# A change to a kernel

A Trainium2 kernel in raw Bass. Each change is traced through the code before it is run; then its result is given, and at the end why.

## The inputs

From the reference program:

~~~python
kernel_name = 'mk_macaron_d1_jaxref_r4_02c34a'
~~~

The reference program's inputs, by name, type and shape:

~~~text
L0_attn_x: float32 [8, 512, 256]
L0_attn_Wq: float32 [256, 256]
L0_attn_Wk: float32 [256, 256]
L0_attn_Wv: float32 [256, 256]
L0_attn_Wb: float32 [256, 4]
L0_attn_qc_w: float32 [256, 4]
L0_attn_kc_w: float32 [256, 4]
L0_attn_vc_w: float32 [256, 4]
L0_attn_fir_s: float32 [4, 64, 3]
L0_attn_fir_l: float32 [4, 64, 31]
L0_attn_gW1: float32 [1280, 128]
L0_attn_gb1: float32 [128]
L0_attn_gW2: float32 [128, 4]
L0_attn_gb2: float32 [4]
L0_attn_temp: float32 [4]
L0_attn_eps_floor: float32 [4, 4]
L0_attn_onorm_w: float32 [64]
L0_attn_Wo: float32 [256, 256]
L0_ffn_w1: float32 [256, 1024]
L0_ffn_b1: float32 [1024]
L0_ffn_w2: float32 [1024, 256]
L0_ffn_b2: float32 [256]
~~~

## The kernel

This version passes the check below. Parts that the changes do not touch are left out, as marked.

~~~python
from contextlib import ExitStack
import concourse.bass as bass
from concourse import mybir
F32 = mybir.dt.float32
F32R = mybir.dt.float32r
ALU = mybir.AluOpType
ACT = mybir.ActivationFunctionType
AX = mybir.AxisListType
SEQS, T, C = 8, 512, 256
P = 128
TILES = T // P
HALVES = C // P
HEADS, D = 4, 64
HID = 1024
KT = HID // P
CHUNK = 32
CPT = P // CHUNK
UNITS = TILES * HEADS
BR = 4
CONV = 4
# ... lines 21 to 26 left out
def macaron_kernel(nc, x, Wq, Wk, Wv, Wb, qc_w, kc_w, vc_w, fir_s, fir_l, gW1, gb1, gW2, gb2,
                   temp, eps_floor, onorm_w, Wo, w1, b1, w2, b2, out):
    ctx = ExitStack()
    with ctx:
        def sb(name, shape, dt=F32):
            return ctx.enter_context(nc.sbuf_tensor(name, shape, dt))
        def sem(name):
            return ctx.enter_context(nc.semaphore(name))
# ... lines 35 to 38 left out
        ident = sb("ident", [P, P])
# ... lines 40 to 44 left out
        wqkv_hi, wqkv_lo = sb("wqkv_hi", [P, 3, HALVES, C], F32R), sb("wqkv_lo", [P, 3, HALVES, C], F32R)
        wo_hi, wo_lo = sb("wo_hi", [P, HALVES, C], F32R), sb("wo_lo", [P, HALVES, C], F32R)
        wh_hi, wh_lo = sb("wh_hi", [P, HALVES, P], F32R), sb("wh_lo", [P, HALVES, P], F32R)
# ... lines 48 to 58 stand in the diff
        floor_b = sb("floor_b", [P, HEADS, BR])
        onorm_col = sb("onorm_col", [P, 1])
        arena = sb("arena", [P, 8, TILES * C])
# ... lines 62 to 73 left out
        sq = arena[:, 5, :].rearrange("p (n t) -> p n t", n=2)
        sq_u = arena[:, 5, :].rearrange("p (u d) -> p u d", u=UNITS)
# ... lines 76 to 81 left out
        xt_hi, xt_lo = sb("xt_hi", [P, HALVES, T], F32R), sb("xt_lo", [P, HALVES, T], F32R)
# ... lines 83 to 89 left out
        qk_fm = sb("qk_fm", [P, HALVES, 2, T])
        v_fm = sb("v_fm", [P, HALVES, T])[:, :, :]
# ... lines 92 to 95 left out
        y_half = v_shift[0:D, 2:4, 32:WIDE]
        l_pair = v_shift[:, 4, 32:WIDE].rearrange("p (u j) -> p u j", j=CHUNK)
# ... lines 98 to 104 stand in the diff
        l_tok = sb("l_tok", [P, UNITS, CHUNK])
        at_tok = sb("at_tok", [P, UNITS, P])
# ... lines 107 to 111 left out
        ms_tok, mx_tok = sb("ms_tok", [P, UNITS + HEADS, BR]), sb("mx_tok", [P, UNITS + HEADS, BR])
        stat_fm = sb("stat_fm", [P, T])
# ... lines 114 to 124 left out
        def stat_row(n):
            return stat_rows[n // 8][:, n % 8, :]
# ... lines 127 to 136 stand in the diff
        emptied = [sem(f"emptied{n}") for n in range(8)]
        STATE = 7
        MERGE = [("y1", (5, 6)), ("x12", (0, 1)), ("t21", (7,)), ("y2", (5, 6)), ("xab", (0, 1))]
        RECUR = [("rec", (5, 6)), ("o", (0, 1) * TILES), ("state", (STATE,))]
        FFN_A = [("upa", (2, 3) + (2,) * (KT - 2)), ("outa", (3, 4))]
        STATS = [("dv_t", (3, 4, 0, 1)), ("gate", (7, 2, 5, 6))]
# ... lines 143 to 156 stand in the diff
        back = [MERGE, RECUR, STATS, STAT, LOGIT, MIX, FFN_C]
        both = [MERGE, RECUR, FFN_A, STATS, LN2, V, STAT, K, LOGIT, FIR, Q, MIX, V_T, FFN_C, L_OFF]
        ORDER = {"head": sum(front + [NEXT], first), "body": sum(both + [NEXT], []),
# ... lines 160 to 165 stand in the diff
                self.mode = mode
                self.i = None if mode == "head" else i
                self.j = 0 if mode == "head" else None if mode == "tail" else i + 1
# ... lines 169 to 187 left out
        def claim(pe, at, what, k=0):
            b, uses, _ = content(at, what, k)
            pe.wait_ge(emptied[b], uses)
            return BANKS[b], filled[b]
        def where(at, what, k=0):
            b, _, _ = content(at, what, k)
            return BANKS[b], filled[b]
        def arrive(eng, at, what, k=0):
            b, _, fills = content(at, what, k)
            eng.wait_ge(filled[b], fills)
            return BANKS[b], emptied[b]
        def copied(eng, at, what, k=0):
            b, uses, _ = content(at, what, k)
            eng.wait_ge(emptied[b], uses + 1)
# ... lines 202 to 223 left out
        silu_made = sem("silu_made")
        v_stored = sem("v_stored")
        v_shifted = sem("v_shifted")
        kq_squared = sem("kq_squared")
# ... lines 228 to 245 left out
        dl_made = sem("dl_made")
        stat_squared = sem("stat_squared")
# ... lines 248 to 253 stand in the diff
        exp_made = sem("exp_made")
        mix_made = sem("mix_made")
# ... lines 256 to 258 left out
        norm_made = sem("norm_made")
        passed = sem("passed")
# ... lines 261 to 275 stand in the diff
        block = ctx.enter_context(nc.Block())
        @block.sync
        def _(sp):
            sp.sem_inc(y_stored, 1)
            loads = 0
            def load(dst, src, **kw):
                nonlocal loads
                loads += 1
                sp.dma_start(dst, src, **kw).then_inc(c_loaded, 16)
            def load_x(n):
                src = x_v[n:n + 1] if isinstance(n, int) else x_v[bass.ds(n, 1)]
                sp.dma_start(x_in[:, :, :], src.rearrange("a p t c -> (a p) t c")).then_inc(x_loaded, 16)
# ... lines 288 to 294 left out
            sp.dma_start(wh_st, gW1[0:C, :].rearrange("(k p) n -> p k n", p=P)).then_inc(w_loaded, 16)
# ... lines 296 to 300 left out
            for s in range(CONV):
                rows = slice(32 * s, 32 * s + 32)
                load(taps_l[rows, :, 1:LONG + 1], fir_l.rearrange("h d j -> (h d) j").rearrange("(g c) j -> c g j", c=32))
                load(taps_s[rows, :, 1:SHORT + 1], fir_s.rearrange("h d j -> (h d) j").rearrange("(g c) j -> c g j", c=32))
            rows = gW1[C:C + 3 * BR * D, :].rearrange("(s d) n -> d s n", d=D)
# ... lines 306 to 328 left out
            sp.wait_ge(const_made, CONST_MADE)
            def one_pass(at):
                if at.front:
# ... lines 332 to 335 left out
                    sp.wait_ge(silu_made, 6 * j + 2)
                    sp.dma_start(v_dram.rearrange("h p t -> p h t"), v_fm).then_inc(v_stored, 16)
                    sp.wait_ge(v_stored, 16 * j + 16)
                    for s in range(CONV):
                        sp.dma_start(v_shift[32 * s:32 * s + 32, :, PAD + s:PAD + T],
                                     v_dram.rearrange("h (g c) t -> c (h g) t", c=32)[:, :, 0:T - s]).then_inc(v_shifted, 16)
# ... lines 342 to 366 left out
            sp.wait_ge(y_stored, SEQS * 16 + 1)
        @block.gpsimd
        def _(pool):
            made = 0
            def make(ins):
                nonlocal made
                made += 1
                ins.then_inc(const_made, 1)
                pool.wait_ge(const_made, made)
# ... lines 376 to 379 left out
            make(pool.memset(ident[:, :], 0.0))
            make(pool.affine_select(out=ident[:, :], in_=ident[:, :], compare_op=ALU.not_equal, fill=1.0, base=0,
                                    pattern=[[-1, P]], channel_multiplier=1))
# ... lines 383 to 389 stand in the diff
                make(pool.affine_select(out=low_strict[rows, :], in_=low_strict[rows, :], compare_op=ALU.is_gt, fill=0.0,
                                        base=0, pattern=[[-1, CHUNK]], channel_multiplier=1))
                make(pool.affine_select(out=eye32[rows, :], in_=eye32[rows, :], compare_op=ALU.not_equal, fill=1.0,
                                        base=0, pattern=[[-1, CHUNK]], channel_multiplier=1))
            make(pool.affine_select(out=up_incl[:, :], in_=up_incl[:, :], compare_op=ALU.is_ge, fill=0.0,
                                    base=0, pattern=[[1, P]], channel_multiplier=-1))
# ... lines 396 to 409 stand in the diff
            assert made == CONST_MADE, ("CONST_MADE", made)
            pool.wait_ge(setup_dve, SETUP_FFN)
            def one_pass(at):
                if at.back:
                    pool.wait_ge(y_stored, 16 * at.i + 1)
                    pool.wait_ge(x1_made, 2 * at.i + 2)
                    pool.sem_inc(passed, 1)
                    pool.tensor_copy(x2_tok[:, :, :], x1_tok[:, :, :]).then_inc(x2_begun, 1)
                    pool.wait_ge(x2_begun, at.i + 1)
                if at.front:
# ... lines 420 to 428 left out
                    for k in range(1, CHUNK - 1):
# ... lines 430 to 432 left out
                        pool.tensor_tensor(prod, l_inv[:, k + 1:, k:k + 1].broadcast_to(shape),
                                           l_inv[:, k:k + 1, 0:k].broadcast_to(shape), ALU.mult).then_inc(inverted, 1)
                        n += 1
                        pool.wait_ge(inverted, INV_STEPS * j + n)
                        pool.tensor_tensor(l_inv[:, k + 1:, 0:k], l_inv[:, k + 1:, 0:k], prod, ALU.add).then_inc(inverted, 1)
# ... lines 438 to 440 left out
                    pool.sem_inc(passed, 1)
# ... lines 442 to 444 left out
                    pool.sem_inc(passed, 1)
# ... lines 446 to 449 left out
                    pool.sem_inc(passed, 1)
# ... lines 451 to 459 left out
        def _(act):
            act.wait_ge(ffn_loaded, 4 * 16)
            def root(n, seq):
                act.wait_ge(var_made[n], seq + 1)
                act.activation(std[n], std[n], ACT.Sqrt).then_inc(std_made[n], 1)
            def high(at, n, seq, what):
                for h in range(HALVES):
                    bank, _ = arrive(act, at, what, h)
                    act.activation(xt_hi[:, h, :], bank, ACT.Copy).then_inc(xhi_made[n], 1)
# ... lines 469 to 473 left out
            def out_of(at, what, k, dst, func=ACT.Copy, src=None, **kw):
                bank, read = arrive(act, at, what, k)
                act.activation(dst, bank if src is None else src(bank), func, **kw).then_inc(read, 1)
            def stat_square(at, n):
# ... lines 478 to 482 left out
                src = (dv_tok if n % 2 else f_tok)[:, us, :, :].rearrange("p u s d -> p (u s d)")
                act.activation(sq[:, n % 2, :], src, ACT.Square).then_inc(stat_squared, 1)
            def one_pass(at):
                i, j = at.i, at.j
                def tap(m):
# ... lines 488 to 490 left out
                    act.activation(conv_acc[:, m % 2, :], bank, ACT.Identity,
                                   scale=conv_col[:, KQV[m // 2], m % 2, CONV - 1:CONV]).then_inc(tap_made, 1)
# ... lines 493 to 496 left out
                def gate_gelu(h):
                    act.wait_ge(pre_made, HEADS * i + h + 1)
                    act.activation(pre[:, h, :], pre[:, h, :], ACT.Gelu, bias=gb1_col[:, 0:1]).then_inc(hm_made, 1)
# ... lines 500 to 510 left out
                def du_copy(t):
                    act.wait_ge(du_ready, TILES * i + t + 1)
                    act.activation(du[:, :, :, :], psum[:, 5:7, 0:HALVES * D].rearrange("p a (h d) -> p a h d", h=HALVES),
                                   ACT.Copy).then_inc(du_made, 1)
                def s_copy(t):
                    act.wait_ge(s_ready, (TILES - 1) * i + t + 1)
                    act.activation(s_sb[:, :, :], BANKS[STATE][:, 0:HALVES * D].rearrange("p (h d) -> p h d", h=HALVES),
                                   ACT.Copy).then_inc(s_made, 1)
                def pairs(bank):
                    return bank.rearrange("p (u j) -> p u j", j=CHUNK)
                if at.back:
# ... lines 522 to 526 left out
                    out_of(at, "t21", 0, t_low[32:64, :, :, 0:CHUNK],
                           src=lambda b: b[32:64, :].rearrange("p (g u j) -> p g u j", g=2, j=CHUNK))
# ... lines 529 to 565 left out
                if at.front:
                    high(at, 1, j, "ln2")
                    if not at.back:
                        act.wait_ge(c_loaded, C_LOADED * 16)
# ... lines 570 to 602 stand in the diff
                        out_of(at, "k_t", t, arena[:, 0, 512 * t:512 * t + 512])
                    out_of(at, "hidden", 0, hid_fm[:, :])
                if at.back:
                    act.wait_ge(lshift_made, i + 1)
                    act.activation(lg[:, :, :], lg[:, :, :], ACT.Exp).then_inc(exp_made, 1)
# ... lines 608 to 619 stand in the diff
                    act.wait_ge(onrm_made, i + 1)
                    act.activation(onrm[:, :], onrm[:, :], ACT.Sqrt).then_inc(oroot_made, 1)
                if at.front:
                    act.wait_ge(qnrm_made, j + 1)
                    act.activation(nrm[:, 1, :], nrm[:, 1, :], ACT.Sqrt).then_inc(qroot_made, 1)
                if at.back:
                    high(at, 3, i, "mix_t")
                if at.front:
# ... lines 628 to 632 left out
                    for t in range(TILES):
                        out_of(at, "f_t", t, f_tok[:, HEADS * t:HEADS * t + HEADS, :, :],
                               src=lambda k: k.rearrange("p (u s d) -> p u s d", s=2, d=D))
# ... lines 636 to 651 left out
                if at.mode == "head":
                    act.wait_ge(setup_dve, SETUP_DVE)
            every_pass(act, one_pass)
        def product3(pe, dst, a_hi, a_lo, b_hi, b_lo, first, last, **kw):
            pe.matmul(dst, a_hi, b_hi, start=first, stop=False, **kw)
            pe.matmul(dst, a_hi, b_lo, start=False, stop=False, **kw)
            return pe.matmul(dst, a_lo, b_hi, start=False, stop=last, **kw)
        @block.tensor
        def _(pe):
            pe.wait_ge(const_made, IDENT_MADE)
            def gate_sums(at):
                pe.wait_ge(const_made, CONST_MADE)
                pe.wait_ge(c_loaded, C_LOADED * 16)
                bank, full = claim(pe, at, "sums", 0)
                for n, pair in enumerate(((0, 1), (1, 0), (2, 3))):
                    for half, b in enumerate(pair):
                        last = pe.matmul(bank[:, P * n:P * n + P], mean_sel[:, half, :], stat_row(3 * b), start=(half == 0),
                                         stop=(half == 1))
                last.then_inc(full, 1)
                bank, full = claim(pe, at, "sums", 1)
# ... lines 672 to 678 stand in the diff
                bank, full = claim(pe, at, what, k)
                for n in range(4):
                    last = pe.transpose(bank[:, P * n:P * n + P], src(n), ident[:, :])
                last.then_inc(full, 1)
# ... lines 683 to 686 left out
            def to_tok(at, what, src):
                for t in range(2):
                    turn(at, what, t, lambda n: src(n % 2)[:, P * (2 * t + n // 2):P * (2 * t + n // 2) + P])
# ... lines 690 to 693 left out
            def ffn_step(at, f, seq, n):
                kind, m, k = STEPS[n]
                up, outs = ("upa", "outa") if f == 0 else ("upc", "outc")
                if kind == "up":
                    bank, full = claim(pe, at, up, m) if k == 0 else where(at, up, m)
# ... lines 699 to 706 left out
                    if k == HALVES - 1:
                        last.then_inc(full, 1)
                else:
                    if k == 0:
                        pe.wait_ge(h_split[f], KT * seq + m + 1)
                    bank, full = claim(pe, at, outs, k) if m == 0 else where(at, outs, k)
# ... lines 713 to 716 left out
                    if m == KT - 1:
                        last.then_inc(full, 1)
# ... lines 719 to 726 left out
            def merge(at):
# ... lines 728 to 731 left out
                pe.sem_inc(passed, 1)
                for u in range(UNITS):
                    for q in range(2):
                        rows = slice(D * q + 32, D * q + 64)
# ... lines 736 to 745 left out
                for u in range(UNITS):
                    for q in (1, 0):
                        rows = slice(D * q, D * q + 32)
# ... lines 749 to 771 left out
                for u in range(UNITS):
                    if u % 8 == 0:
                        copied(pe, at, "y2", u // 8)
                        pe.sem_inc(passed, 1)
# ... lines 776 to 782 left out
            def tile_step(at, t):
# ... lines 784 to 787 left out
                pe.sem_inc(passed, 1)
                if t > 0:
                    pe.wait_ge(s_made, (TILES - 1) * i + t)
                    pe.wait_ge(du_made, TILES * i + t)
                    pe.sem_inc(passed, 1)
# ... lines 793 to 800 left out
                    pe.sem_inc(passed, 1)
                for h, p, half, part, cols in by_head:
                    src = rhs_tok[:, p, half, :] if t > 0 else c1v[:, 0, h, :]
# ... lines 804 to 811 left out
                pe.sem_inc(passed, 1)
# ... lines 813 to 824 left out
            def projection(at, what, m, which):
                bank, full = claim(pe, at, what, m)
                cols = slice(P * m, P * m + P)
                for k in range(HALVES):
                    last = product3(pe, bank, wqkv_hi[:, which, k, cols], wqkv_lo[:, which, k, cols], xt_hi[:, k, :],
                                    xt_lo[:, k, :], k == 0, k == HALVES - 1)
                last.then_inc(full, 1)
            def gate_f(at, h):
                bank, _ = claim(pe, at, "gate", h)
                pe.matmul(bank, gate_w[:, h % 2, :], f_fm[:, h, :], start=True, stop=False)
# ... lines 835 to 860 stand in the diff
                        for b in range(2):
                            rows = slice(D * b, D * b + D)
                            last = pe.matmul(grams[b][0][32 * c:32 * c + 32, 32 * u:32 * u + 32], qk_fm[rows, half, 0, cols],
# ... lines 864 to 888 stand in the diff
                for n in range(4):
                    t, half = 2 * r + n // 2, n % 2
                    toks = slice(P * t, P * t + P)
                    for p in range(2):
                        rows = slice(D * p, D * p + D)
                        last = pe.matmul(banks[p][0][:, P * n:P * n + P], qk_fm[rows, half, 0, toks], qk_fm[rows, half, 1, toks],
                                         start=True, stop=True)
                        if n == 3:
                            last.then_inc(banks[p][1], 1)
            def off_diagonal(at, what):
                banks = [claim(pe, at, what, p) for p in range(2)]
                pe.sem_inc(passed, 1)
                wide = what == "lhalf"
                for u in range(UNITS // 2):
                    t, half = u // HALVES, u % HALVES
                    for q in (1,) if wide else (0, 1):
# ... lines 905 to 907 left out
                        for p in range(2):
                            rows = slice(D * p, D * p + D)
# ... lines 910 to 913 left out
            def firs(at, a, slots):
                fir = [claim(pe, at, "fir", 2 * a + p) if slots[0] == 0 else where(at, "fir", 2 * a + p) for p in range(2)]
                for n in slots:
                    for p in range(2):
                        for g in range(2):
                            col = D * (1 - p if n else p) + 32 * g
                            group = 2 * (2 * a + p) + g
                            at_t = 4 * (n - 1) if n else PAD
                            last = pe.matmul(fir[p][0][col:col + 32, :], fir_w[:, group, n - 1 if n else TAPG, :],
                                             v_shift[:, group, at_t:at_t + T], start=(n < 2), stop=(n in (0, TAPG)))
                        if n == TAPG:
                            last.then_inc(fir[p][1], 1)
            def one_pass(at):
# ... lines 927 to 934 left out
                else:
                    turn_rows(at, "first", xn_made[0], j + 1)
                    pe.wait_ge(setup_dve, SETUP_FFN)
# ... lines 938 to 952 left out
                if at.front:
                    copied(pe, at, "ln2", 0)
                    copied(pe, at, "ln2", 1)
                    if not at.back:
                        pe.wait_ge(setup_dve, SETUP_LARGE)
                    projection(at, "v", 0, 2)
# ... lines 959 to 983 stand in the diff
                                        k == 0, k == HALVES - 1)
                    last.then_inc(full, 1)
                if at.back:
                    bank, full = claim(pe, at, "logit")
                    for h in range(HEADS):
                        pe.wait_ge(hm_made, HEADS * i + h + 1)
                        last = pe.matmul(bank[32 * h:32 * h + 32, :], w2g_pad[:, h % 2, :], pre[:, h, :],
                                         start=True, stop=True)
                    last.then_inc(full, 1)
# ... lines 993 to 995 left out
                if at.back:
                    copied(pe, at, "logit")
# ... lines 998 to 1014 stand in the diff
                    for b in range(2):
                        bank, full = claim(pe, at, "wo", b)
                        for t in (2 * b, 2 * b + 1):
                            for k in range(HALVES):
                                rows = slice(P * t, P * t + P)
                                last = product3(pe, bank[:, C * (t % 2):C * (t % 2) + C], xt_hi[:, k, rows], xt_lo[:, k, rows],
                                                wo_hi[:, k, :], wo_lo[:, k, :], k == 0, k == HALVES - 1)
                        last.then_inc(full, 1)
                if at.front:
                    firs(at, 1, range(7, 9))
                    to_tok(at, "v_t", lambda h: v_fm[:, h, :])
# ... lines 1026 to 1031 stand in the diff
                    turn_rows(at, "ln3", xn_made[2], i + 1)
                    for n in range(attend_at):
                        ffn_step(at, 1, i, n)
# ... lines 1035 to 1055 left out
        def _(dve):
            setup = 0
            def step(ins):
                nonlocal setup
                setup += 1
                ins.then_inc(setup_dve, 1)
            def settle():
                dve.wait_ge(setup_dve, setup)
            def split_weights(hi, lo, staged):
                dims = (slice(None),) * len(hi.shape)
                step(dve.tensor_copy(hi[dims], staged))
                settle()
                step(dve.tensor_tensor(lo[dims], staged, hi[dims].bitcast(F32), ALU.subtract))
            def fir_weights(s):
                rows = slice(32 * s, 32 * s + 32)
# ... lines 1071 to 1076 left out
            def small_weights():
# ... lines 1078 to 1080 left out
                settle()
                step(dve.tensor_tensor(gbt_col[:, :], gb2_col[:, :], tinv_col[:, :], ALU.mult))
                step(dve.tensor_scalar(floor_b[:, :, :], floor_b[:, :, :], 1e-7, 0.1, ALU.max, ALU.min))
# ... lines 1084 to 1089 stand in the diff
                                       ALU.add))
# ... lines 1091 to 1101 stand in the diff
                i, j = at.i, at.j
                links = at.count(lambda m: DVE_STEPS[m])
                n = 0
                def link(ins):
                    nonlocal n
                    n += 1
                    ins.then_inc(dve_step, 1)
                    dve.wait_ge(dve_step, links + n)
                def stats(k, src):
# ... lines 1111 to 1113 left out
                    dve.sem_inc(passed, 1)
# ... lines 1115 to 1117 left out
                    dve.tensor_scalar(std[k], mv[k][:, :, 1], 1e-5, None, ALU.add).then_inc(var_made[k], 1)
# ... lines 1119 to 1125 left out
                def low(k, seq, what):
                    for h in range(HALVES):
                        bank, read = arrive(dve, at, what, h)
                        dve.wait_ge(xhi_made[k], 2 * seq + h + 1)
                        ins = dve.tensor_tensor(xt_lo[:, h, :], bank, xt_hi[:, h, :].bitcast(F32), ALU.subtract)
                        if k > 0:
                            ins.then_inc(read, 1)
# ... lines 1133 to 1137 left out
                def split(f, seq, m):
                    copied(dve, at, ("upa", "upc")[f], m)
                    if m >= RING:
                        dve.wait_ge(h_used[f], (KT - 1) * seq + m - RING + 1)
# ... lines 1142 to 1232 left out
                else:
# ... lines 1234 to 1242 left out
                    for m in range(KT):
# ... lines 1244 to 1249 left out
                        elif m == 3:
                            dve.wait_ge(const_made, CONST_MADE)
                            dve.wait_ge(c_loaded, C_LOADED * 16)
# ... lines 1253 to 1282 left out
                def hidden(h):
# ... lines 1284 to 1287 left out
                def attend(r):
                    for p in range(2):
                        bank, read = arrive(dve, at, f"at{r}", p)
# ... lines 1291 to 1302 stand in the diff
                    link(dve.tensor_tensor(c1[:, :], rows_tok[:, 1, :], inv[:, 0, :], ALU.mult))
                    link(dve.scalar_tensor_tensor(out=c2n[:, :], in0=c1[:, :], scalar=-1.0, in1=inv[:, 0, :],
                                                  op0=ALU.mult, op1=ALU.mult))
                    for b in range(2):
                        bank, read = arrive(dve, at, "gram", b)
                        shape = [P, UNITS // 2, CHUNK]
                        link(dve.tensor_tensor(l_tok[:, b::2, :], bank[:, 0:UNITS // 2 * CHUNK].rearrange("p (u j) -> p u j", j=CHUNK),
                                               c2n[:, b::2].unsqueeze(2).broadcast_to(shape), ALU.mult))
                        dve.sem_inc(read, 1)
# ... lines 1312 to 1321 stand in the diff
                    dve.reciprocal(inv[:, 1, :], nrm[:, 1, :])
                def off_diagonal(what):
                    for p in range(2):
                        bank, read = arrive(dve, at, what, p)
                        if what == "lhalf":
                            dve.tensor_tensor(l_half[:, :, p::2, :], bank[D:P, :].rearrange("p (g u j) -> p g u j", g=2, j=D),
                                              c2n[D:P, :].rearrange("p (g u) -> p g u", g=2)[:, :, p::2].unsqueeze(3)
                                              .broadcast_to([D, 2, UNITS // 4, D]), ALU.mult).then_inc(read, 1)
                        else:
                            dve.tensor_tensor(l_pair[:, p::2, :], bank[:, 0:UNITS // 2 * CHUNK].rearrange("p (u j) -> p u j", j=CHUNK),
                                              c2n[:, p::2].unsqueeze(2).broadcast_to([P, UNITS // 2, CHUNK]),
                                              ALU.mult).then_inc(read, 1)
                if at.front:
# ... lines 1335 to 1341 stand in the diff
                        conv(m)
                if at.back:
# ... lines 1344 to 1349 left out
                if at.back:
# ... lines 1351 to 1355 left out
                    dve.tensor_tensor(lg[:, :, :], lg[:, :, :], per_row(lmax[:, :], BR), ALU.subtract).then_inc(lshift_made, 1)
# ... lines 1357 to 1360 left out
                    rows = lg[:, :, :].rearrange("p (t h) b -> p t (h b)", t=TILES)
# ... lines 1362 to 1366 left out
                    for src, s in ((f_tok, 0), (dv_tok, 2)):
                        link(dve.tensor_tensor(src[:, :, :, :], src[:, :, :, :],
# ... lines 1369 to 1374 stand in the diff
                    dve.tensor_scalar(onrm[:, :], oss[:, :], 1.0 / D, 1e-5, ALU.mult, ALU.add).then_inc(onrm_made, 1)
                    dve.wait_ge(oroot_made, i + 1)
# ... lines 1377 to 1384 stand in the diff
                if at.next:
                    dve.wait_ge(x_loaded, 16 * j + 32)
# ... lines 1387 to 1402 left out
                    normalise(0, j + 1, x_in)
                if at.back:
# ... lines 1405 to 1410 stand in the diff
                    attend(1)
                if at.back:
# ... lines 1413 to 1443 left out
~~~

## The check

Each version is built for the chip and then run in the instruction-level simulator with its race detector on. The run must end, and the outputs must be finite and agree with the reference within bounds. A version can fail by a data race, a semaphore race, a deadlock, NaN or inf, wrong values, a read of memory that it has not written, or a refusal by the build. The simulator fills memory that was never written with NaN and refuses most reads of bytes that still belong to an earlier tile.

## Change 1, to the kernel above

~~~diff
--- before.py
+++ after.py
@@ -48,11 +48,11 @@
         b1_col = sb("b1_col", [P, KT])
         b2_half = sb("b2_half", [P, C])
         wb_pad = sb("wb_pad", [P, HALVES, 32])
+        wb_hi, wb_lo = sb("wb_hi", [P, HALVES, 32], F32R), sb("wb_lo", [P, HALVES, 32], F32R)
         conv_col = sb("conv_col", [P, 3, HALVES, CONV])
         fir_w = sb("fir_w", [P, GROUPS, TAPG + 1, 32])
         gate_w = sb("gate_w", [P, 3, P])
-        gate_st = sb("gate_st", [2 * 32, HEADS, P])
-        kq_sel = sb("kq_sel", [P, HALVES, 32])
+        gate_st = sb("gate_st", [P, 2, P])
         gb1_col = sb("gb1_col", [P, 1])
         w2g_pad = sb("w2g_pad", [P, 2, 32])
         temp_col, tinv_col, gb2_col, gbt_col = (sb(n, [P, 1]) for n in ("temp_col", "tinv_col", "gb2_col", "gbt_col"))
@@ -98,7 +98,7 @@
         y_pair = v_shift[:, 5, 32:WIDE].rearrange("p (u j) -> p u j", j=CHUNK)
         t_low = v_shift[:, 6:8, 32:WIDE].rearrange("p g (u j) -> p g u j", j=D)
         f_fm = sb("f_fm", [P, HEADS, T])
-        rows_fm = sb("rows_fm", [96, T])
+        beta_fm = sb("beta_fm", [32, T])
         rows_tok = sb("rows_tok", [P, 3, UNITS])
         nrm, inv = sb("nrm", [P, 2, UNITS]), sb("inv", [P, 2, UNITS])
         c1, c2n = sb("c1", [P, UNITS]), sb("c2n", [P, UNITS])
@@ -127,10 +127,11 @@
         taps_l = f_fm[:, 0, 0:GROUPS * (LONG + 1)].rearrange("p (g n) -> p g n", g=GROUPS)
         taps_s = f_fm[:, 1, 0:GROUPS * CONV].rearrange("p (g n) -> p g n", g=GROUPS)
         at_flat = at_tok[:, :, :].rearrange("p u i -> p (u i)")
-        stat_sel = at_flat[0:D, 0:4 * BR * 2 * 32].rearrange("p (b m) -> p b m", m=2 * 32)
+        q_sq = at_flat[:, 0:TILES * C].rearrange("p (u d) -> p u d", u=UNITS)
+        stat_sel = at_flat[0:D, 0:4 * BR * P].rearrange("p (b m) -> p b m", m=P)
         mean_sel = v_fm[0:D, 1, 0:2 * P].rearrange("p (a m) -> p a m", a=2)
-        stat_all = v_fm[0:2 * 32, 1, 2 * P:4 * P].rearrange("p (a m) -> p a m", a=2)
-        head_mask = qk_fm[0:2 * 32, 0, 0, 0:HEADS]
+        stat_all = v_fm[:, 1, 2 * P:4 * P].rearrange("p (a m) -> p a m", a=2)
+        head_mask = qk_fm[:, 0, 0, 0:HEADS]
         psum = ctx.enter_context(nc.psum_tensor("psum", [P, 8, 512], F32))
         BANKS = [psum[:, n, :] for n in range(8)]
         filled = [sem(f"filled{n}") for n in range(8)]
@@ -143,14 +144,14 @@
         LN2 = [("ln2", (4, 0))]
         V = [("v", (1, 3))]
         STAT = [("stat", (4,))]
-        K = [("k", (0, 1)), ("rows", (3,)), ("gram", (0, 1)), ("rows_t", (3,)), ("q", (4, 7)), ("k_t", (2, 5)), ("hidden", (3,))]
-        LOGIT = [("logit", (6,)), ("logit_t", (6,))]
+        K = [("k", (0, 1)), ("beta", (4,)), ("q", (3, 7)), ("beta_t", (4,)), ("k_t", (0, 1)), ("gram", (5, 6)), ("hidden", (2,))]
+        LOGIT = [("logit", (4,)), ("logit_t", (4,))]
         FIR = [("fir", (0, 1, 2, 5))]
-        Q = [("rows_q", (3,)), ("rows_qt", (6,)), ("at0", (4, 7))]
-        MIX = [("mix_t", (0, 1)), ("wo", (3, 6))]
-        V_T = [("v_t", (0, 1)), ("f_t", (2, 5, 4, 7)), ("lhalf", (0, 1))]
-        FFN_C = [("ln3", (3, 6)), ("upc", (2, 3) * (KT // 2)), ("outc", (5, 6))]
-        L_OFF = [("at1", (4, 7)), ("lpair", (0, 1))]
+        Q = [("q_t", (3, 7))]
+        MIX = [("mix_t", (6, 4)), ("wo", (0, 1))]
+        V_T = [("v_t", (3, 7)), ("f_t", (2, 5, 6, 4)), ("at0", (0, 1)), ("lhalf", (3, 7))]
+        FFN_C = [("ln3", (6, 4)), ("upc", (2, 4) * (KT // 2)), ("outc", (5, 6))]
+        L_OFF = [("at1", (0, 1)), ("lpair", (3, 7))]
         NEXT = [("next", (0, 1))]
         first = [("next", (2, 6)), ("upa", (2, 0) * (KT // 2)), ("outa", (3, 4)), ("sums", (5, 1))]
         front = [LN2, V, K, FIR, Q, V_T, L_OFF]
@@ -160,6 +161,7 @@
                  "last": sum(both, []), "tail": sum(back, [])}
         ORDER = {m: [(w, k, b) for w, bs in o for k, b in enumerate(bs)] for m, o in ORDER.items()}
         QUIET = ("rec", "state")
+        STAT_HEADS = ((0, 1, 2, 3), (2, 3, 0, 1))
         KQV = (2, 0, 1)
         class Pass:
             def __init__(self, mode, i=None):
@@ -248,6 +250,7 @@
         stat_used = sem("stat_used")
         max_made = sem("max_made")
         stat_made = sem("stat_made")
+        half_stats = sem("half_stats")
         pre_made = sem("pre_made")
         hm_made = sem("hm_made")
         lshift_made = sem("lshift_made")
@@ -261,15 +264,15 @@
         dve_step = sem("dve_step")
         INV_STEPS = 2 * (CHUNK - 2) + 2
         T_LOADS = CPT + 2 * (CPT - 1)
-        DVE_STEPS = {"head": 48, "body": 81, "last": 76, "tail": 38}
-        CONST_MADE, C_LOADED, SETUP_DVE = 57, 57, 30
+        DVE_STEPS = {"head": 49, "body": 82, "last": 77, "tail": 38}
+        CONST_MADE, C_LOADED, SETUP_DVE = 60, 57, 36
         ZEROED, IDENT_MADE = 5, 7
-        SETUP_FFN, SETUP_LARGE = 5, 24
+        SETUP_FFN, SETUP_LARGE = 5, 26
         x_v = x.rearrange("b (t p) c -> b p t c", p=P)
         out_v = out.rearrange("b (t p) c -> b p t c", p=P)
         def every_pass(eng, one_pass):
             one_pass(Pass("head"))
-            with eng.Fori(0, SEQS - 2) as i:
+            for i in range(SEQS - 2):
                 one_pass(Pass("body", i))
             one_pass(Pass("last", SEQS - 2))
             one_pass(Pass("tail", SEQS - 1))
@@ -383,7 +386,7 @@
             assert made == IDENT_MADE
             for t, v in ((low_strict[:, :], 1.0), (up_incl[:, :], 1.0), (eye32[:, :], 0.0), (x_t[:, :, :], 0.0),
                          (stat_sel, 0.0), (mean_sel, 0.0), (head_mask, 0.0), (v_shift[:, :, :], 0.0),
-                         (kq_sel[:, :, :], 0.0), (ms_tok[:, :, :], 0.0), (mx_tok[:, :, :], 0.0)):
+                         (ms_tok[:, :, :], 0.0), (mx_tok[:, :, :], 0.0)):
                 make(pool.memset(t, v))
             for c in range(CPT):
                 rows = slice(32 * c, 32 * c + 32)
@@ -396,14 +399,13 @@
             for half in range(2):
                 part = slice(D * half, D * half + D)
                 make(pool.memset(mean_sel[:, half, part], 1.0 / D))
-                for hh in range(HALVES):
-                    make(pool.memset(kq_sel[part, hh, 2 * hh + half:2 * hh + half + 1], 1.0))
             for par in range(2):
                 for st in range(2):
                     for slot in range(BR):
-                        rows = stat_sel[:, BR * (2 * par + st) + slot, 32 * st:32 * st + BR * HEADS]
-                        make(pool.memset(rows.rearrange("d (h s) -> d h s", s=BR)[:, :, slot:slot + 1], 1.0))
-            for n in range(2):
+                        rows = stat_sel[:, BR * (2 * par + st) + slot, D * st:D * st + D].rearrange("d (g m) -> d g m", g=2)
+                        make(pool.memset(rows[:, :, 0:BR * HEADS].rearrange("d g (h s) -> d g h s", s=BR)[:, :, :, slot:slot + 1],
+                                         1.0))
+            for n in range(4):
                 for slot in range(BR):
                     make(pool.affine_select(out=head_mask, in_=head_mask, compare_op=ALU.not_equal, fill=1.0,
                                             base=-(32 * n + slot), pattern=[[-BR, HEADS]], channel_multiplier=1))
@@ -570,33 +572,29 @@
                     tap(0)
                 if at.back:
                     bank, read = arrive(act, at, "stat")
-                    act.activation(stat_fm[32:64, :], bank[32:64, :], ACT.Copy)
-                    act.activation(stat_fm[0:32, :], bank[0:32, :], ACT.Sqrt, scale=1.0 / D).then_inc(read, 1)
+                    act.activation(stat_fm[D:P, :], bank[D:P, :], ACT.Copy)
+                    act.activation(stat_fm[0:D, :], bank[0:D, :], ACT.Sqrt, scale=1.0 / D).then_inc(read, 1)
                 if at.front:
                     tap(1)
                     silu(0)
                     tap(2)
                     silu(1)
                     tap(3)
+                    out_of(at, "beta", 0, beta_fm[:, :], ACT.Sigmoid, src=lambda b: b[0:32, :])
                     silu(2)
                     silu(3)
-                    act.wait_ge(silu_made, 6 * j + 4)
-                    for h in range(HALVES):
-                        act.activation(sq[:, h, :], qk_fm[:, h, 0, :], ACT.Square).then_inc(kq_squared, 1)
-                    rows, read = arrive(act, at, "rows")
-                    act.activation(rows_fm[0:32, :], rows[0:32, :], ACT.Copy)
-                    act.activation(rows_fm[32:64, :], rows[32:64, :], ACT.Sigmoid).then_inc(read, 1)
+                    for t in range(2):
+                        bank, _ = arrive(act, at, "k_t", t)
+                        act.activation(sq[:, t, :], bank, ACT.Square).then_inc(kq_squared, 1)
                     act.wait_ge(nrm_made, j + 1)
                     act.activation(nrm[:, 0, :], nrm[:, 0, :], ACT.Sqrt).then_inc(kqroot_made, 1)
                     tap(4)
                 if at.back:
-                    gate_gelu(0)
-                    gate_gelu(1)
+                    for h in range(HEADS):
+                        gate_gelu(h)
                 if at.front:
                     tap(5)
                 if at.back:
-                    gate_gelu(2)
-                    gate_gelu(3)
                     out_of(at, "logit", 0, lg_fm[:, :], ACT.Identity, bias=gbt_col[:, 0:1], scale=tinv_col[:, 0:1])
                 if at.front:
                     for t in range(2):
@@ -608,12 +606,13 @@
                 if at.front:
                     silu(4)
                     silu(5)
-                    act.wait_ge(silu_made, 6 * j + 6)
-                    for h in range(HALVES):
-                        act.activation(sq[:, h, :], qk_fm[:, h, 1, :], ACT.Square).then_inc(kq_squared, 1)
                     for h in range(2):
                         out_of(at, "fir", h, f_fm[:, h, :])
-                    out_of(at, "rows_q", 0, rows_fm[64:96, :], src=lambda b: b[64:96, :])
+                    for t in range(2):
+                        bank, read = arrive(act, at, "q_t", t)
+                        act.activation(at_flat[:, 512 * t:512 * t + 512], bank, ACT.Square).then_inc(kq_squared, 1)
+                        act.wait_ge(kq_squared, 4 * j + 3 + t)
+                        act.sem_inc(read, 1)
                 if at.back:
                     act.wait_ge(mix_made, i + 1)
                     act.activation(sq_u, f_tok[:, :, 0, :], ACT.Square).then_inc(mix_squared, 1)
@@ -672,7 +671,7 @@
                 for par in range(2):
                     slots = (1, 0, 2, 3) if par else (0, 1, 2, 3)
                     for n in range(2 * BR):
-                        last = pe.matmul(bank[0:64, P * par:P * par + P], stat_sel[:, 2 * BR * par + n, :],
+                        last = pe.matmul(bank[:, P * par:P * par + P], stat_sel[:, 2 * BR * par + n, :],
                                          stat_row(3 * slots[n % BR] + 1 + n // BR), start=(n == 0), stop=(n == 2 * BR - 1))
                 last.then_inc(full, 1)
             def turn(at, what, k, src):
@@ -835,26 +834,32 @@
             def gate_d(at, h):
                 bank, _ = where(at, "gate", h)
                 pe.matmul(bank, gate_w[:, 2, :], dv_fm[h], start=False, stop=False)
-            def gate_stats(at, h):
-                bank, full = where(at, "gate", h)
-                pe.matmul(bank, gate_st[:, h, :], stat_fm[0:64, :], start=False, stop=True).then_inc(full, 1)
-            def k_rows(at):
-                j = at.j
-                bank, full = claim(pe, at, "rows")
+            def gate_stats(at):
+                for s, heads in enumerate(STAT_HEADS):
+                    if s == 1:
+                        pe.wait_ge(half_stats, HEADS * (at.i + 1))
+                        pe.sem_inc(passed, 1)
+                    for g, h in enumerate(heads):
+                        bank, full = where(at, "gate", h)
+                        pe.matmul(bank, gate_st[32 * g:32 * g + 32, s, :], stat_fm[32 * g:32 * g + 32, :],
+                                  start=False, stop=(s == 1)).then_inc(full if s == 1 else half_stats, 1)
+            def beta(at):
+                bank, full = claim(pe, at, "beta")
                 for k in range(HALVES):
-                    for n, part in enumerate((xt_hi, xt_lo)):
-                        pe.matmul(bank[32:64, :], wb_pad[:, k, :], part[:, k, :].bitcast(F32), start=(k + n == 0),
-                                  stop=(k + n == 2))
-                for h in range(HALVES):
-                    pe.wait_ge(kq_squared, 4 * j + h + 1)
-                    last = pe.matmul(bank[0:32, :], kq_sel[:, h, :], sq[:, h, :], start=(h == 0), stop=(h == 1),
-                                     skip_group_check=True)
+                    last = product3(pe, bank[0:32, :], wb_hi[:, k, :], wb_lo[:, k, :], xt_hi[:, k, :], xt_lo[:, k, :],
+                                    k == 0, k == HALVES - 1)
                 last.then_inc(full, 1)
+            def beta_turn(at):
+                copied(pe, at, "beta")
+                bank, full = claim(pe, at, "beta_t")
+                pe.sem_inc(passed, 1)
+                for t in range(TILES):
+                    last = pe.transpose(bank[:, 32 * t:32 * t + 32], beta_fm[:, P * t:P * t + P], ident[0:32, 0:32])
+                last.then_inc(full, 1)
+            def k_products(at):
                 grams = [claim(pe, at, "gram", b) for b in range(2)]
                 pe.sem_inc(passed, 1)
                 for u in range(UNITS // 2):
-                    if u == UNITS // 4:
-                        projection(at, "q", 0, 1)
                     t, half = u // HALVES, u % HALVES
                     for c in range(CPT):
                         cols = slice(P * t + CHUNK * c, P * t + CHUNK * c + CHUNK)
@@ -864,25 +869,6 @@
                                              qk_fm[rows, half, 0, cols], start=True, stop=True)
                             if u == UNITS // 2 - 1 and c == CPT - 1:
                                 last.then_inc(grams[b][1], 1)
-                copied(pe, at, "rows")
-                bank, full = claim(pe, at, "rows_t")
-                pe.sem_inc(passed, 1)
-                for t in range(TILES):
-                    last = pe.transpose(bank[:, 64 * t:64 * t + 64], rows_fm[0:64, P * t:P * t + P], ident[0:64, 0:64])
-                last.then_inc(full, 1)
-            def q_rows(at):
-                bank, full = claim(pe, at, "rows_q")
-                for h in range(HALVES):
-                    pe.wait_ge(kq_squared, 4 * at.j + 2 + h + 1)
-                    last = pe.matmul(bank[64:96, :], kq_sel[:, h, :], sq[:, h, :], start=(h == 0), stop=(h == 1))
-                last.then_inc(full, 1)
-            def q_rows_turn(at):
-                copied(pe, at, "rows_q")
-                bank, full = claim(pe, at, "rows_qt")
-                pe.sem_inc(passed, 1)
-                for t in range(TILES):
-                    last = pe.transpose(bank[:, 32 * t:32 * t + 32], rows_fm[64:96, P * t:P * t + P], ident[64:96, 64:96])
-                last.then_inc(full, 1)
             def attend(at, r):
                 banks = [claim(pe, at, f"at{r}", p) for p in range(2)]
                 pe.sem_inc(passed, 1)
@@ -959,25 +945,27 @@
                 if at.back:
                     pe.wait_ge(max_made, i + 1)
                     bank, full = claim(pe, at, "stat")
-                    for n, src in enumerate((ms_tok, mx_tok)):
-                        src = src[:, :, :].rearrange("p u s -> p (u s)")
-                        for t in range(TILES):
+                    for t in range(TILES):
+                        for n, src in enumerate((ms_tok, ms_tok, mx_tok, mx_tok)):
+                            src = src[:, :, :].rearrange("p u s -> p (u s)")
                             last = pe.matmul(bank[32 * n:32 * n + 32, P * t:P * t + P],
                                              src[:, BR * HEADS * t:BR * HEADS * t + 32], ident[:, :], start=True, stop=True)
                     last.then_inc(full, 1)
                 if at.front:
                     projection(at, "v", 1, 2)
-                    for m in range(2):
-                        projection(at, "k", m, 0)
+                    projection(at, "k", 0, 0)
+                    beta(at)
+                    projection(at, "k", 1, 0)
                 if at.back:
                     pe.wait_ge(stat_made, i + 1)
-                    for h in range(HEADS):
-                        gate_stats(at, h)
-                if at.front:
-                    k_rows(at)
+                    gate_stats(at)
+                if at.front:
+                    projection(at, "q", 0, 1)
+                    beta_turn(at)
+                    pe.wait_ge(silu_made, 6 * j + 4)
+                    to_tok(at, "k_t", lambda h: qk_fm[:, h, 0, :])
+                    k_products(at)
                     projection(at, "q", 1, 1)
-                    to_tok(at, "k_t", lambda h: qk_fm[:, h, 0, :])
-                if at.front:
                     bank, full = claim(pe, at, "hidden")
                     for k in range(HALVES):
                         last = product3(pe, bank, wh_hi[:, k, :], wh_lo[:, k, :], xt_hi[:, k, :], xt_lo[:, k, :],
@@ -998,17 +986,15 @@
                     turn(at, "logit_t", 0, lambda t: lg_fm[:, P * t:P * t + P])
                 if at.front:
                     firs(at, 0, range(1, 9))
-                    q_rows(at)
                     pe.wait_ge(silu_made, 6 * j + 6)
-                    attend(at, 0)
-                    q_rows_turn(at)
-                    firs(at, 1, range(0, 5))
+                    to_tok(at, "q_t", lambda h: qk_fm[:, h, 1, :])
+                    firs(at, 1, range(0, 6))
                 if at.back:
                     pe.wait_ge(norm_made, i + 1)
                     for h in range(HALVES):
                         turn(at, "mix_t", h, lambda t: xn_tok[:, t, P * h:P * h + P])
                 if at.front:
-                    firs(at, 1, range(5, 7))
+                    firs(at, 1, range(6, 7))
                 if at.back:
                     copied(pe, at, "mix_t", 0)
                     copied(pe, at, "mix_t", 1)
@@ -1026,6 +1012,7 @@
                     copied(pe, at, "fir", HEADS - 1)
                     for t in range(TILES):
                         turn(at, "f_t", t, lambda h: f_fm[:, h, P * t:P * t + P])
+                    attend(at, 0)
                     off_diagonal(at, "lhalf")
                 attend_at, pair_at, next_at = 8, 18, len(STEPS) - 4
                 if at.back:
@@ -1084,6 +1071,7 @@
                 step(dve.tensor_scalar(wo_st, wo_st, onorm_col[:, 0:1], None, ALU.mult))
                 settle()
                 split_weights(wo_hi, wo_lo, wo_st)
+                split_weights(wb_hi, wb_lo, wb_pad[:, :, :])
             def gate_weights(at):
                 bank, read = arrive(dve, at, "sums", 0)
                 step(dve.tensor_tensor(gate_w[:, :, :], gate_w[:, :, :], bank[:, 0:3 * P].rearrange("p (b n) -> p b n", b=3),
@@ -1091,11 +1079,15 @@
                 settle()
                 dve.sem_inc(read, 1)
                 bank, read = arrive(dve, at, "sums", 1)
-                step(dve.tensor_copy(stat_all, bank[0:64, 0:2 * P].rearrange("p (b n) -> p b n", b=2)))
+                step(dve.tensor_copy(stat_all, bank[:, 0:2 * P].rearrange("p (b n) -> p b n", b=2)))
                 settle()
                 dve.sem_inc(read, 1)
-                for h in range(HEADS):
-                    step(dve.tensor_scalar(gate_st[:, h, :], stat_all[:, h % 2, :], head_mask[:, h:h + 1], None, ALU.mult))
+                for g in range(4):
+                    rows = slice(32 * g, 32 * g + 32)
+                    for s in range(2):
+                        h = STAT_HEADS[s][g]
+                        step(dve.tensor_scalar(gate_st[rows, s, :], stat_all[rows, h % 2, :], head_mask[rows, h:h + 1], None,
+                                               ALU.mult))
             for bank in emptied:
                 dve.sem_inc(bank, 1)
             def one_pass(at):
@@ -1291,12 +1283,12 @@
                         dve.tensor_tensor(at_tok[:, 8 * r + p:8 * r + 8:2, :], bank.rearrange("p (n i) -> p n i", n=4),
                                           up_incl[:, :].unsqueeze(1).broadcast_to([P, 4, P]), ALU.mult).then_inc(read, 1)
                 def k_rows():
-                    bank, read = arrive(dve, at, "rows_t")
-                    for r in range(2):
-                        ins = dve.tensor_copy(rows_tok[:, r, :].rearrange("p (t h) -> p t h", t=TILES),
-                                              bank[:, 0:TILES * 64].rearrange("p (t r h) -> p t r h", t=TILES, r=2)[:, :, r, 0:HEADS])
-                    link(ins)
+                    bank, read = arrive(dve, at, "beta_t")
+                    link(dve.tensor_copy(rows_tok[:, 1, :].rearrange("p (t h) -> p t h", t=TILES),
+                                         bank[:, 0:TILES * 32].rearrange("p (t h) -> p t h", t=TILES)[:, :, 0:HEADS]))
                     dve.sem_inc(read, 1)
+                    dve.wait_ge(kq_squared, 4 * j + 2)
+                    link(dve.tensor_reduce(rows_tok[:, 0, :], sq_u, AX.X, ALU.add))
                     dve.tensor_scalar(nrm[:, 0, :], rows_tok[:, 0, :], 1e-6, None, ALU.add).then_inc(nrm_made, 1)
                     dve.wait_ge(kqroot_made, j + 1)
                     link(dve.reciprocal(inv[:, 0, :], nrm[:, 0, :]))
@@ -1312,10 +1304,8 @@
                     dve.tensor_tensor(l_tok[:, :, :], l_tok[:, :, :],
                                       low_strict[:, :].unsqueeze(1).broadcast_to([P, UNITS, CHUNK]), ALU.mult).then_inc(l_made, 1)
                 def q_rows():
-                    bank, read = arrive(dve, at, "rows_qt")
-                    link(dve.tensor_copy(rows_tok[:, 2, :].rearrange("p (t h) -> p t h", t=TILES),
-                                         bank[:, 0:TILES * 32].rearrange("p (t h) -> p t h", t=TILES)[:, :, 0:HEADS]))
-                    dve.sem_inc(read, 1)
+                    dve.wait_ge(kq_squared, 4 * j + 4)
+                    link(dve.tensor_reduce(rows_tok[:, 2, :], q_sq, AX.X, ALU.add))
                     dve.tensor_scalar(nrm[:, 1, :], rows_tok[:, 2, :], 1e-6, None, ALU.add).then_inc(qnrm_made, 1)
                 def q_inverse():
                     dve.wait_ge(qroot_made, j + 1)
@@ -1335,7 +1325,7 @@
                     conv(0)
                 if at.back:
                     copied(dve, at, "stat")
-                    link(dve.tensor_scalar(stat_fm[0:32, :], stat_fm[0:32, :], 1e-4, None, ALU.max))
+                    link(dve.tensor_scalar(stat_fm[0:D, :], stat_fm[0:D, :], 1e-4, None, ALU.max))
                     dve.sem_inc(stat_made, 1)
                 if at.front:
                     for m in range(1, 4):
@@ -1369,6 +1359,8 @@
                                                mix_w[:, :, s:s + 2].unsqueeze(3).broadcast_to([P, UNITS, 2, D]), ALU.mult))
                     link(dve.tensor_tensor(f_tok[:, :, :, :], f_tok[:, :, :, :], dv_tok[:, :, :, :], ALU.add))
                     dve.tensor_tensor(f_tok[:, :, 0, :], f_tok[:, :, 0, :], f_tok[:, :, 1, :], ALU.add).then_inc(mix_made, 1)
+                if at.front:
+                    q_rows()
                 if at.back:
                     dve.wait_ge(mix_squared, i + 1)
                     link(dve.tensor_reduce(oss[:, :], sq_u, AX.X, ALU.add))
@@ -1377,8 +1369,6 @@
                     link(dve.reciprocal(oinv[:, :], onrm[:, :]))
                     dve.tensor_tensor(xn_u, f_tok[:, :, 0, :], per_row(oinv[:, :], D), ALU.mult).then_inc(norm_made, 1)
                 if at.front:
-                    q_rows()
-                    attend(0)
                     q_inverse()
                 if at.back:
                     low(3, i, "mix_t")
@@ -1405,6 +1395,7 @@
                     split(1, i, 2)
                 if at.front:
                     off_diagonal("lhalf")
+                    attend(0)
                 if at.back:
                     split(1, i, 3)
                 if at.front:
~~~

### Trace

1. Hunks in order.
 - Buffers: `wb_hi/wb_lo` added, `gate_st` becomes [P,2,P], `kq_sel` is dropped, and `rows_fm` becomes `beta_fm` [32,T].
 - Views: `q_sq` added on `at_flat`. `stat_sel`, `stat_all` and `head_mask` widen.
 - Bank lists K, LOGIT, Q, MIX, V_T, FFN_C and L_OFF change. `STAT_HEADS` and semaphore `half_stats` are new, and five constants change.
 - `eng.Fori` becomes a Python `range`.
 - Pool: constants rebuilt.
 - ACT: stat halves, beta sigmoid, squares of `k_t` and `q_t` from PSUM, gelu order.
 - PE: 128-row stat sums, `gate_stats` on four row strips, `beta`, `beta_turn`, `k_products`, `q_t`; `attend(0)` moved later.
 - DVE: wb split, eight `gate_st` steps, `k_rows` and `q_rows` by reduce, `q_rows` and `attend(0)` moved.

2. Space per partition: `gate_st` 2048 to 1024 bytes, `kq_sel` minus 256, wb pair plus 512, `beta_fm` equal to `rows_fm`. The sum falls by 768 bytes.

3. Do the counts agree?
 - CONST_MADE: 57, minus one `kq_sel` memset, minus four selector memsets, plus eight extra `affine_select` (n now 0..3, four slots) gives 60.
 - SETUP_DVE: two wb steps and four more `gate_st` steps give 36. The gate part is 2+8=10, so 26 steps come before it, equal to SETUP_LARGE.
 - DVE_STEPS: `k_rows` gains one link (copy, then reduce) and `q_rows` swaps one for one, so 49, 82, 77, 38. All agree.

4. Unrolled loop. `i` is now 0..5 as a Python integer, the kind "last" and "tail" already pass. `load_x` accepts an integer. Semaphore targets keep their values.

5. Gate statistics layout. `stat` writes `ms` to partitions 0-31 and 32-63 and `mx` to 64-95 and 96-127. ACT copies the upper half and roots the lower.
 - `stat_sel` puts st=0 at columns 0-63 and st=1 at 64-127, twice each, so `stat_all` has matching rows. Its 16*128=2048 columns fill `at_flat` exactly.
 - `head_mask` is set at row 32n+slot+4h for all four n.
 - s=0 gives heads 0,1 the `ms` part and 2,3 the `mx` part; s=1 gives strip 0 head 2, strip 1 head 3, strip 2 head 0, strip 3 head 1. Every head gets both once, with parity `h % 2`.

6. Can two row strips write one bank together? The Trainium skill's PSUM page says different row tiles may not access one bank at once. Within s=0 the banks are 7,2,5,6, all different. Head 0 comes again from strip 2 in s=1, after `pe.wait_ge(half_stats, HEADS * (at.i + 1))`. On pass 0 four increments meet 4; on the tail 32 meet 32. Only PE increments it, and it cannot run ahead of its own wait. K=32 at partition 96 is one of the allowed strip starts. Accumulation uses start=False after `gate_f`'s start=True, over the same 128 partitions.

7. `wb_hi/wb_lo`: who writes before PE reads? `split_weights` writes both inside the first 26 steps. PE in the head waits `SETUP_LARGE` before `projection(at, "v", 0, 2)`, ahead of `beta`. The load of `wb_pad` stands in omitted lines.

8. Bank order against PE issue order, body pass.
 - Bank 4, from ln2 on: ln2, stat, beta, beta_t, logit, logit_t, mix_t, f_t, ln3, upc.
 - Bank 3, from v1 on: v1, q0, q_t0, v_t0, lhalf, lpair.
 - Bank 7, from gate0 on: gate0, q1, q_t1, v_t1, lhalf, lpair.
 - Banks 0/1, from k on: k, k_t, fir, wo, at0, at1, next.
 - Banks 5/6, from gate on: gate, gram, then fir3/mix_t, f_t, then ln3 on bank 6, then outc.
 - Bank 2, from gate1 on: gate1, hidden, fir2, f_t0, upc.
 Each matches the order of the `claim` calls printed.

9. Does the K section wait on itself? ACT runs tap(3), the beta sigmoid, silu(2), silu(3); PE issues k0, beta, k1, gate_stats, q0, then `beta_turn`. `k_t` follows `pe.wait_ge(silu_made, 6 * j + 4)`. ACT squares both banks, DVE reduces after `kq_squared` 4j+2, then `nrm_made` frees ACT. `gram` now needs the gate banks 5 and 6 emptied, hence DVE's `hidden(2)` and `hidden(3)` ahead of `k_rows`. Those calls are in omitted lines 1344-1349, under `if at.back:` right before; this stays undecided and is a risk, not a finding.

10. `k_t` is read twice by ACT: Square, then `out_of` to the arena, and only the second increments `emptied`. `fir` 0/1 claims after it. ACT reaches that copy after reading `logit`, which PE issued from `hm_made` earlier, so there is no cycle.

11. Square layout. `turn` puts tile 2t+n//2 and half n%2 at columns 128n, so flat index is 64u+d with u=4*tile+head. `sq_u` and `q_sq` use that same view. The reduce yields [P,16], as `rows_tok` requires.

12. `sq` reuse. The k squares follow ACT's stat read, hence `max_made` and the earlier reductions. `mix_squared` overwrites it after `mix_made`, which DVE raises after the linked k reduce. In the head, ACT passes `nrm_made` first.

13. `q_sq` lies in `at_tok` units 0..7. Could PE still read the old units, or `stat_sel`? ACT waits for `filled` of `q_t`, raised by a transpose issued after those readers, and the tensor-engine page says MATMULs complete in program order. DVE's `attend(0)` overwrites `q_sq` after the linked reduce in `q_rows`. `kq_squared` for j=0: k gives 2, q gives 3 and 4; ACT's own waits are 3 and 4, DVE's 4. For j=7 they are 31 and 32.

14. Moved `q_rows`: DVE raises `mix_made`, then waits for q squares. ACT does those before its `mix_made` wait, and PE's `q_t` precedes `norm_made`. ACT then roots `onrm` and `nrm` in turn, with both inputs made by then. No cycle.

15. Moved `attend(0)`: `at1` claims banks 0/1, freed by DVE only after `split(1, i, 2)`. Has PE issued upc 2 by then? at1 comes after eight FFN steps. Two steps per up plus, if outs also take two, up0, up1, up2, out0 fit in eight. `STEPS` is omitted; eight looks chosen for it. `lhalf` and `at0` are issued before those steps, so neither blocks upc.

16. `firs(at, 1, ...)`: ranges 0-5, 6, 7-8 cover nine slots once, claim at slot 0.

17. Wider staging: `stat_all` and `head_mask` now use rows 64-127, and `stat_sel` twice the columns. Whether another staged weight lies there is in omitted lines. The printed overwriters are `silu` writes in the head, after DVE's setup reads and conv.

18. Weighing: no printed line yields a fault. The riskiest new access is the square into `at_tok`, closed by `arrive(act, at, "q_t", t)`. Remaining doubts are a deadlock through unseen DVE order or `STEPS`, then overlap in unseen staging. The forecast is a pass.

Verdict before the run: it passes the check (chance of passing: 77 in 100).

### Result

The version passed the check. It also gave the right result on a Trainium2 chip.

## Why change 1 passed

A near version failed with a data race:

~~~text
PsumBankConflict: PSUM bank conflict (core 0): PE WRITE(psum) and the earlier PE WRITE(psum) both use PSUM bank 5, partitions 0-31, and nothing orders them: the earlier instruction is PE instruction #887 and engine PE is only synchronized with PE instructions through #860. PSUM collision: two Tensor Engine matmuls from different row tiles (stationary operands at SBUF partitions 64 and 0, tiling mode 32x128) write the same PSUM bank quadrant (partitions 0-127 and 0-127) without ordering. The PE array runs different row tiles of one tiling mode concurrently; on trn2 this is NRT error 1004 (PSUM_COLLISION) at 4 or more fp32 columns per matmul and silently wrong sums at 1-2 columns.
[cut]
~~~

From that version to this one:

~~~diff
--- before.py
+++ after.py
@@ -251,4 +251,5 @@
         max_made = sem("max_made")
         stat_made = sem("stat_made")
+        half_stats = sem("half_stats")
         pre_made = sem("pre_made")
         hm_made = sem("hm_made")
@@ -836,10 +837,11 @@
             def gate_stats(at):
                 for s, heads in enumerate(STAT_HEADS):
+                    if s == 1:
+                        pe.wait_ge(half_stats, HEADS * (at.i + 1))
+                        pe.sem_inc(passed, 1)
                     for g, h in enumerate(heads):
                         bank, full = where(at, "gate", h)
-                        last = pe.matmul(bank, gate_st[32 * g:32 * g + 32, s, :], stat_fm[32 * g:32 * g + 32, :],
-                                         start=False, stop=(s == 1))
-                        if s == 1:
-                            last.then_inc(full, 1)
+                        pe.matmul(bank, gate_st[32 * g:32 * g + 32, s, :], stat_fm[32 * g:32 * g + 32, :],
+                                  start=False, stop=(s == 1)).then_inc(full if s == 1 else half_stats, 1)
             def beta(at):
                 bank, full = claim(pe, at, "beta")
~~~

The easiest place to break was `gate_stats`. Four K=32 row strips each write a whole gate bank, and each head gets one product from strips of the lower half and one from the upper. With `STAT_HEADS = ((0, 1, 2, 3), (2, 3, 0, 1))` and gate banks `(7, 2, 5, 6)`, a round touches four different banks, but the second round returns to all four from other row tiles.

The line that holds it is `pe.wait_ge(half_stats, HEADS * (at.i + 1))`, fed by the increment on every s=0 matmul: 4 on the first back pass, 32 on the tail.

The near version lacks that wait and increment. Its message names bank 5 and stationary operands at partitions 64 and 0. Bank 5 is head 2: strip 2 (partition 64) in s=0, then strip 0 (partition 0) in s=1, the first matmul of the second round. PE was "only synchronized with PE instructions through #860", while the earlier write was #887.

The rule comes from the message and the PSUM skill page: row tiles may run concurrently, so PE queue order does not keep two of them out of one bank; software must synchronise.

The trace in hindsight. The forecast was right. Step 6 decided it: it named the row-tile hazard, the reuse of head 0's bank and the wait with targets 4 and 32, which recount.

Step 17 is false where it says "The printed overwriters are the `silu` writes": for `stat_sel`, the printed overwriters are ACT's squares into `at_flat`, then DVE's `attend(0)`, and `attend(1)` for the upper 1024 columns; step 13 had already treated the first two.

Step 1 miscounts where it says "five constants change": the diff changes four named constants, `DVE_STEPS`, `CONST_MADE`, `SETUP_DVE` and `SETUP_LARGE`. The other counts hold: minus 768 bytes, 60, 36, 26, 49/82/77/38.

Steps 7 and 9 leaned on left-out lines; step 15 guessed the contents of `STEPS`; step 17 left unseen staging open. The simulator pass finds no deadlock from the `hidden` order or from eight FFN steps, and no wrong value from staging overlap. The chip result was right too.

To carry over. When a matmul group is split into row strips of one tiling mode that return to the same PSUM bank quadrant from another strip, look for a wait that covers the earlier strip's matmuls before the later strip (here on a semaphore that they raise), or an explicit drain; issue order on the Tensor Engine is not enough.
